# A change to a kernel

A Trainium2 kernel in raw Bass. Each change is traced through the code before it is run; then its result is given, and at the end why.

## The inputs

From the reference program:

~~~python
kernel_name = 'mk_conv_attn_hybrid_d2_conv_nchw128_r2_6cfd5d'
~~~

The reference program's inputs, by name, type and shape:

~~~text
x: float32 [2, 64, 32, 32]
L0_conv_Wq: float32 [64, 64]
L0_conv_bq: float32 [64]
L0_conv_Wk: float32 [64, 64]
L0_conv_bk: float32 [64]
L0_conv_Wv: float32 [64, 64]
L0_conv_bv: float32 [64]
L0_conv_Wo: float32 [64, 64]
L0_conv_bo: float32 [64]
L0_conv_gn_w: float32 [64]
L0_conv_gn_b: float32 [64]
L1_attn_v_matrix: float32 [4, 8, 1, 64, 64]
L1_attn_q_matrix: float32 [4, 8, 1, 64, 64]
L1_ffn_router_w: float32 [64, 8]
L1_ffn_router_b: float32 [8]
L1_ffn_expert_w: float32 [8, 64, 64]
L1_ffn_expert_b: float32 [8, 64]
~~~

## The kernel

This version passes the check below. Parts that the changes do not touch are left out, as marked.

~~~python
from contextlib import ExitStack
import concourse.bass as bass
from concourse import mybir
ALU = mybir.AluOpType
ACT = mybir.ActivationFunctionType
AX_X = mybir.AxisListType.X
F32 = mybir.dt.float32
BF16 = mybir.dt.bfloat16
U32 = mybir.dt.uint32
P = 128
B = 2
C = 64
N = 1024
H = 8
DH = C // H
HG = 4
NG = H // HG
NH = 512
HALVES = N // NH
TT = N // P
QB = 256
QT = QB // P
BLOCKS = [(b, g, qb) for b in range(B) for g in range(NG) for qb in range(N // QB)]
UNITS = TT * len(BLOCKS)
PAIRS = HG // 2
VW = 32
LAYERS = 4
NHEAD = 8
E = 8
SCALE = float(DH) ** -0.5
EPS = 1e-5
# ... lines 32 to 35 left out
MAX_ROW = 96
SCORE_ROWS = MAX_ROW + 3
LEAD = 15
PV_LAG = 3
# ... lines 40 to 52 stand in the diff
        def sem(name):
            return ctx.enter_context(nc.semaphore(name))
        parts_dram = nc.dram_tensor("parts_scratch", (B, STORED, P, N), BF16, kind="Internal").ap()
        max_dram = nc.dram_tensor("max_scratch", (len(BLOCKS), 3 * HG * QT, P), BF16, kind="Internal").ap()
        psum = ctx.enter_context(nc.psum_tensor("psum", [P, 8, 512], F32))
        cen2 = psum[:, 2:6, :].rearrange("p a (h n) -> p (a h) n", h=2)
        x_sb = sb("x_sb", [P, N])
        wqk_sb = sb("wqk_sb", [P, B, P])
        wv_sb = sb("wv_sb", [P, P])
# ... lines 62 to 74 stand in the diff
        ident_bf = cbf_sb[:, 0, :]
        select = cbf_sb[:, 1:, :]
        part = [sb(f"part{i}", [P, B, N], BF16) for i in range(3)]
        rest = sb("rest", [P, B, N])
        warm = sb("warm", [P, 2])
        qop = sb("qop", [P, B, H, N], BF16)
# ... lines 81 to 86 left out
        probs = sb("probs", [P, P_RING, HG, QB])
        o_sb = sb("o_sb", [P, 2, QB])
        rden = sb("rden", [P, 2, QT, HG])
        attn = sb("attn", [P, TT, B, C])
# ... lines 91 to 111 stand in the diff
        tt_f = sb("tt_f", [P, P])
        cen_rw = sb("cen_rw", [P, P + B * E])
        lg = sb("lg", [P, TT * B, E])
        lg2 = sb("lg2", [P, TT * B, E])
# ... lines 116 to 119 left out
        hot1 = sb("hot1", [P, TT * B, E])
        hot2 = sb("hot2", [P, TT * B, E])
        dlt = sb("dlt", [P, TT * B])
        ed = sb("ed", [P, TT * B])
        gate1 = sb("gate1", [P, TT * B])
        gate2 = sb("gate2", [P, TT * B])
        gates = sb("gates", [P, TT * B, E])
        gate_rest = sb("gate_rest", [P, TT * B, E])
        gate_part = sb("gate_part", [P, TT, P], BF16)
        gate_t = sb("gate_t", [P, N], BF16)
        expb_part = sb("expb_part", [P, 3, P], BF16)
        expb_rest = sb("expb_rest", [P, P])
# ... lines 132 to 148 stand in the diff
            if 0 <= v < UNITS:
                blk, k = divmod(v, TT)
                jobs.append(("max", blk, k // QT, k % QT))
            if v >= TT + 2 and (v - 2) % TT == 0 and (v - 2) // TT <= len(BLOCKS):
                jobs.append(("max_t", (v - 2) // TT - 1, 0, 0))
# ... lines 154 to 159 stand in the diff
            return max(r for r, job in enumerate(SLOT_JOBS) if job[:2] == (kind, blk)) + 1
        block = ctx.enter_context(nc.Block())
        @block.sync
        def _(sp):
            sp.dma_start(x_sb[:], x).then_inc(S["in_x"], 16)
            sp.dma_start(cols_sb[:], cols).then_inc(S["in_qk"], 16)
            sp.dma_start(wqk_sb[:], wqk).then_inc(S["in_qk"], 16)
            sp.dma_start(wv_sb[:], wv).then_inc(S["in_v"], 16)
            sp.dma_start(bv_sb[:], bv_row).then_inc(S["in_v"], 16)
            sp.dma_start(cbf_sb[:], cbf.rearrange("p (a n) -> p a n", n=P)).then_inc(S["in_c"], 16)
            sp.dma_start(kop[MAX_ROW:SCORE_ROWS, :, :, :], ones).then_inc(S["in_c"], 16)
            sp.wait_ge(S["zeroed_q"], 1)
            sp.wait_ge(S["zeroed_k"], 1)
# ... lines 173 to 201 left out
            sp.dma_start(consts_sb[:], consts[:, 0:6 * P].rearrange("p (a n) -> p a n", n=P)).then_inc(S["in_ident"], 16)
            store_parts(1)
            max_rows(2)
            operands(1, 0)
            max_rows(3)
            operands(1, 1)
# ... lines 208 to 218 stand in the diff
                sp.wait_ge(S["out_done"], c + 1)
                sp.dma_start(out[:, c * NH:(c + 1) * NH], res[:, c * NH:(c + 1) * NH]).then_inc(S["out_written"], 16)
            sp.wait_ge(S["out_written"], 32)
        @block.tensor
        def _(pe):
# ... lines 224 to 230 left out
            for t in range(TT):
                last = nc.tensor.matmul(psum[:, 2 + t // 4, (t % 4) * P:(t % 4 + 1) * P], x_sb[:, t * P:(t + 1) * P],
# ... lines 233 to 235 left out
            def fill_slot(job):
                kind, blk, j, t = job
                r = slot[0]
                slot[0] += 1
                if r >= 2:
                    pe.wait_ge(S["slot_free"], r - 1)
                b, g, qb = BLOCKS[blk]
                if kind == "max":
# ... lines 244 to 248 left out
                    for c in range(2):
                        last = nc.tensor.matmul(psum[:, 2 * (r % 2) + c, :], q,
                                                kop[0:MAX_ROW, b, g * HG + j, c * NH:(c + 1) * NH], start=True, stop=True)
                elif kind == "max_t":
                    pe.wait_ge(S["max_split"], blk + 1)
# ... lines 254 to 259 stand in the diff
                    for q in range(QT):
                        last = nc.tensor.transpose(psum[:, 2 * (r % 2), q * P:(q + 1) * P],
                                                   o_sb[:, blk % 2, q * P:(q + 1) * P], ident)
                last.then_inc(S["slot_full"], 1)
            def scores(u, pair):
                blk, mt = divmod(u, TT)
                b, g, qb = BLOCKS[blk]
                s = PAIRS * u + pair
                if mt == 0 and pair == 0:
                    pe.wait_ge(mrow_in[blk % 2], 16 * (blk // 2 + 1))
# ... lines 270 to 274 left out
                for i in range(2):
                    h = g * HG + 2 * pair + i
                    last = nc.tensor.matmul(psum[:, ST_BANKS[s % len(ST_BANKS)], i * QB:(i + 1) * QB],
# ... lines 278 to 280 left out
                last.then_inc(S["st_full"], 1)
            def values(u):
                blk, mt = divmod(u, TT)
                b, g, qb = BLOCKS[blk]
                pe.wait_ge(S["exp_done"], PAIRS * (u + 1))
                if mt == 0 and blk:
                    pe.wait_ge(S["o_copied"], blk)
                if u == 0:
                    pe.wait_ge(S["v_ready"], 1)
                for j in range(HG):
                    last = nc.tensor.matmul(psum[j * VW:(j + 1) * VW, PV_BANK, 0:QB], v_aug[:, mt, b, g * HG + j, :],
# ... lines 292 to 299 stand in the diff
                if jobs and not late:
                    fill_slot(jobs.pop(0))
                if 0 <= u < UNITS:
                    scores(u, 1)
                if jobs and not late:
                    fill_slot(jobs.pop(0))
                if 0 <= u - PV_LAG < UNITS:
# ... lines 307 to 331 stand in the diff
                pe.wait_ge(S["z_ready"], c + 1)
                for t in range(4 * c, 4 * c + 4):
                    last = nc.tensor.matmul(psum[:, 6, 0:P], z[:, t, :], z[:, t, :], start=t == 0, stop=t == TT - 1)
# ... lines 335 to 358 stand in the diff
                    nc.tensor.matmul(psum[:, 6, 0:P], gram[:], w_l[:], start=True, stop=True).then_inc(S["u_full"], 1)
                    nc.tensor.matmul(psum[:, 7, 0:P], w_l[:], tt_l[:] if l else ident,
                                     start=True, stop=True).then_inc(S["tt_full"], 1)
                    pe.wait_ge(S["u_ready"], l + 1)
                    nc.tensor.matmul(psum[:, 5, 0:P], w_l[:], u_l[:], start=True, stop=True).then_inc(S["gram_full"], 1)
                else:
                    nc.tensor.matmul(psum[:, 7, 0:P], tt_l[:], w_l[:], start=True, stop=True).then_inc(S["tt_full"], 1)
            pe.wait_ge(S["tt_ready"], LAYERS)
            pe.wait_ge(S["zt_ready"], 2)
# ... lines 368 to 371 left out
            for c in range(2):
                pe.wait_ge(S["t2_ready"], c + 1)
                for t in range(4 * c, 4 * c + 4):
                    last = nc.tensor.matmul(cen2[:, t, 0:P + B * E], t2[:, t * P:(t + 1) * P], cen_rw[:],
                                            start=True, stop=True, skip_group_check=True)
                last.then_inc(S["cen2_full"], 1)
            for c in range(2):
                pe.wait_ge(S["y_ready"], c + 1)
                for b in range(B):
                    for t in range(4 * c, 4 * c + 4):
                        last = nc.tensor.transpose(psum[:, YT_BANKS[2 * c + b], (t % 4) * P:(t % 4 + 1) * P],
                                                   y[:, t, b, :, :], ident)
# ... lines 384 to 412 stand in the diff
            def zero(op, b):
                return nc.gpsimd.memset(op[ZERO_FROM:MAX_ROW, b, :, :].bitcast(U32), 0)
            zero(kop, 0).then_inc(S["zeroed_k"], 1)
            pool.wait_ge(S["zeroed_k"], 1)
            nc.gpsimd.memset(v_aug[:], 0.0).then_inc(S["pool_chain"], 1)
            pool.wait_ge(S["pool_chain"], 1)
            nc.gpsimd.memset(v_aug[:, :, :, :, DH:DH + 1], 1.0).then_inc(S["zeroed_v"], 1)
            pool.wait_ge(S["zeroed_v"], 1)
            zero(kop, 1).then_inc(S["zeroed_k"], 1)
# ... lines 422 to 430 stand in the diff
                pool.wait_ge(S["pool_chain"], chain[0])
            split_done = {}
            def split(first, parts, rest_, last_inc):
                link(nc.gpsimd.tensor_copy(parts[0], first))
                link(nc.gpsimd.tensor_tensor(rest_, first, parts[0], ALU.subtract))
                link(nc.gpsimd.tensor_copy(parts[1], rest_))
                nc.gpsimd.tensor_tensor(parts[2], rest_, parts[1], ALU.subtract).then_inc(S[last_inc], 1)
                split_done[last_inc] = split_done.get(last_inc, 0) + 1
                pool.wait_ge(S[last_inc], split_done[last_inc])
            for blk in range(len(BLOCKS)):
                pool.wait_ge(S["slot_free"], jobs_until("max", blk))
                if blk >= 2:
                    pool.wait_ge(S["slot_free"], jobs_until("max_t", blk - 2))
                i = blk % 2
                split(negmax[:, i, :], [max_part[:, i, s, :] for s in range(3)], max_rest[:, i, :], "max_split")
                if blk == 0:
                    nc.gpsimd.memset(gate_part[:].bitcast(U32), 0).then_inc(S["gate_zeroed"], 1)
                    pool.wait_ge(S["gate_zeroed"], 1)
# ... lines 449 to 463 stand in the diff
            nc.scalar.activation(warm[:, 1:2], warm[:, 0:1], ACT.Exp).then_inc(S["warm"], 1)
            act.wait_ge(S["in_qk"], 32)
            for b in range(B):
                for hf in range(HALVES):
                    act.wait_ge(S["qk_full"], HALVES * b + hf + 1)
                    nc.scalar.activation(part[0][:, b, hf * NH:(hf + 1) * NH], psum[:, 4 + HALVES * b + hf, :],
                                         ACT.Identity, bias=cols_sb[:, 0:1]).then_inc(S["part_h"], 1)
                for hf in range(HALVES):
                    act.wait_ge(S["part_r"], HALVES * b + hf + 1)
                    nc.scalar.activation(part[1][:, b, hf * NH:(hf + 1) * NH], rest[:, b, hf * NH:(hf + 1) * NH],
                                         ACT.Copy).then_inc(S["part_m"], 1)
            for u in range(UNITS + PV_LAG + 1):
                if u < UNITS:
                    if u >= P_RING:
                        act.wait_ge(S["pv_done"], u - P_RING + 1)
                    for pair in range(PAIRS):
                        s = PAIRS * u + pair
                        act.wait_ge(S["st_full"], s + 1)
                        nc.scalar.activation(probs[:, u % P_RING, 2 * pair:2 * pair + 2, :],
                                             psum[:, ST_BANKS[s % len(ST_BANKS)], :].rearrange("p (i n) -> p i n", i=2),
                                             ACT.Exp, scale=SCALE).then_inc(S["exp_done"], 1)
                w = u - PV_LAG - (TT - 1)
                if w >= 0 and w % TT == 0:
                    blk = w // TT
                    act.wait_ge(S["pv_done"], TT * (blk + 1))
# ... lines 489 to 516 stand in the diff
                nc.scalar.activation(tt_l[:] if l < LAYERS - 1 else tt_f[:], psum[:, 7, 0:P],
                                     ACT.Copy).then_inc(S["tt_ready"], 1)
            for c in range(2):
# ... lines 520 to 535 stand in the diff
            chain = [0]
            def link(ins):
                chain[0] += 1
                ins.then_inc(S["dve_chain"], 1)
                dve.wait_ge(S["dve_chain"], chain[0])
            V.memset(warm[:], 0.0).then_inc(S["warm"], 1)
# ... lines 542 to 557 left out
            for t in range(TT):
                last = V.tensor_tensor(v_aug[:, t, :, :, 0:DH].rearrange("p b h d -> p (b h) d"),
# ... lines 560 to 562 left out
            for r, (kind, blk, j, t) in enumerate(SLOT_JOBS):
                bank = 2 * (r % 2)
# ... lines 565 to 567 left out
                if kind == "max":
                    if j == 0 and t == 0 and blk >= 2:
                        dve.wait_ge(S["max_split"], blk - 1)
                    V.tensor_reduce(negmax[:, i, j * QT + t:j * QT + t + 1],
                                    psum[:, bank:bank + 2, :].rearrange("p a n -> p (a n)"), AX_X, ALU.max,
                                    negate=True).then_inc(S["slot_free"], 1)
                elif kind == "max_t":
                    if blk >= 2:
# ... lines 576 to 581 stand in the diff
                    dst = attn[:, qb * QT:(qb + 1) * QT, b, g * HG * DH:(g + 1) * HG * DH]
# ... lines 583 to 604 stand in the diff
            for c in range(2):
# ... lines 606 to 632 stand in the diff
                    V.tensor_copy(u_l[:], psum[:, 6, 0:P]).then_inc(S["u_ready"], 1)
                    dve.wait_ge(S["gram_full"], l + 1)
                    V.tensor_copy(gram[:], psum[:, 5, 0:P]).then_inc(S["gram_ready"], 1)
            for c in range(2):
# ... lines 637 to 650 stand in the diff
            def over_tokens(v):
                return v[:].rearrange("p (o e) -> p o e", o=1).broadcast_to([P, G16, E])
            dve.wait_ge(S["in_rest"], 16 * IN_REST)
            V.tensor_tensor(lg[:].rearrange("p (t b) e -> p t b e", b=B),
                            cen2[:, :, P:P + B * E].rearrange("p t (b e) -> p t b e", b=B),
                            rstd[:].rearrange("p (t b o) -> p t b o", b=B, o=1).broadcast_to([P, TT, B, E]),
                            ALU.mult).then_inc(S["logits_read"], 1)
            dve.wait_ge(S["logits_read"], 1)
            link(V.tensor_tensor(lg[:], lg[:], over_tokens(rb_sb), ALU.add))
            def one_hot_of_largest(logits, largest, hot):
# ... lines 661 to 664 left out
                link(V.tensor_tensor(hot[:], over_tokens(weight_sb), over_e(pick), ALU.is_equal))
            one_hot_of_largest(lg, m1, hot1)
            link(V.scalar_tensor_tensor(out=lg2[:], in0=hot1[:], scalar=-3e38, in1=lg[:], op0=ALU.mult, op1=ALU.add))
# ... lines 668 to 679 stand in the diff
            gr = gate_rest[:].rearrange("p (t b) e -> p t (b e)", b=B)
            link(V.tensor_copy(gp[0], gf))
# ... lines 682 to 694 stand in the diff
            V.tensor_tensor(res[:, NH:], psum[:, MOE_BANKS[1], :], t2[:, NH:], ALU.add).then_inc(S["out_done"], 1)
def kernel(**inputs):
    import numpy as np
# ... lines 698 to 710 left out
    wqk = np.zeros((P, B, P), f32)
    for b in range(B):
        wqk[b * C:(b + 1) * C, b] = qk
# ... lines 714 to 723 stand in the diff
    expb[:3 * B * E] = np.tile(diag(get["ffn_expert_b"]), (3, 1))
    rb_row = np.broadcast_to(get["ffn_router_b"], (P, E))
    eye = np.eye(P, dtype=f32)
    group = C // 8
# ... lines 728 to 741 stand in the diff
    ones = np.ones((3, B, H, N), bf)
# ... lines 743 to 749 stand in the diff
        args.append(nc.dram_tensor(f"in_{name}", a.shape, mybir.dt.from_np(a.dtype), kind="ExternalInput").ap())
    args.append(nc.dram_tensor("out", (P, N), F32, kind="ExternalOutput").ap())
    conv_attn_hybrid_kernel(nc, *args)
    r = run_bass_kernel_spmd(nc, [arrays], core_ids=[0])
    return r.results[0]["out"].reshape(B, C, 32, 32)
~~~

## The check

Each version is built for the chip and then run in the instruction-level simulator with its race detector on. The run must end, and the outputs must be finite and agree with the reference within bounds. A version can fail by a data race, a semaphore race, a deadlock, NaN or inf, wrong values, a read of memory that it has not written, or a refusal by the build. The simulator fills memory that was never written with NaN and refuses most reads of bytes that still belong to an earlier tile. The race detector takes semaphore waits and drains, with what follows from them, as order. Queue order serves between TensorE's matmuls and transposes, except in the row-tile case below; on another engine it does not order a compute instruction's write after an earlier compute instruction's read, whatever the distance. It also counts as data races, when nothing orders them, two engines on one PSUM bank and 32-partition quadrant, reads included; two matmuls from different row tiles of one tiling mode into one bank and quadrant; and two Pool instructions in which different Q7 cores both read or both write the same 16 partitions, the cores being counted from each operand's start partition. A wait on an engine's compute instruction covers its earlier compute instructions. Most reads of SBUF or PSUM bytes last written under another tensor's name are refused, padding included.

## Change 1, to the kernel above

~~~diff
--- before.py
+++ after.py
@@ -40,13 +40,19 @@
 ST_BANKS = (4, 5, 6)
 PV_BANK = 7
 P_RING = 8
-IN_REST = 9
+IN_REST = 10
+PROJ_BANKS = (1, 3)
+CEN_BANKS = (0, 2)
 YT_BANKS = (6, 7, 0, 1)
-GB_BANKS = (3, 4, 5, 0)
+GT_BANKS = (2, 5)
+GB_BANKS = (3, 4, 5, 0, 1)
 MOE_BANKS = (6, 7)
-GB_LAG = 3
-MOE = [(c, b, k) for c in range(2) for b in range(B) for k in range(E // 2)]
-def conv_attn_hybrid_kernel(nc, x, wqk, wv, wo, cols, bv_row, vt, qt, router, expw, expb, rb_row, consts, cbf, ones, out):
+GB_LAG = 4
+MOE = [(c, b, k) for c in range(2) for k in range(E // 2) for b in range(B)]
+BY_POOL = [i for i in range(len(MOE)) if i % 3 == 1]
+BY_DVE = [i for i in range(len(MOE)) if i not in BY_POOL]
+SCALED = 6
+def conv_attn_hybrid_kernel(nc, x, wqk, wv, wo, cols, bv_row, vt, q_pairs, router, expw, expb, rb_row, consts, cbf, ones, out):
     with ExitStack() as ctx:
         def sb(name, shape, dt=F32):
             return ctx.enter_context(nc.sbuf_tensor(name, shape, dt))
@@ -62,13 +68,14 @@
         wo_sb = sb("wo_sb", [P, P])
         cols_sb = sb("cols_sb", [P, 4])
         bv_sb = sb("bv_sb", [P, P])
-        vt_sb = sb("vt_sb", [P, LAYERS, NHEAD * C])
-        qt_sb = sb("qt_sb", [P, LAYERS * NHEAD, P])
+        vt_sb = sb("vt_sb", [P, LAYERS, 2, NHEAD // 2 * C])
+        q_pair = sb("q_pair", [P, LAYERS, NHEAD // 2, C])
         rw_sb = sb("rw_sb", [P, B * E])
         expw_sb = sb("expw_sb", [P, E // 2, C])
         expb_sb = sb("expb_sb", [P, P])
         rb_sb = sb("rb_sb", [P, E])
         consts_sb = sb("consts_sb", [P, 6, P])
+        eye2_sb = sb("eye2_sb", [P, C])
         ident, centre, neg_avg, avg, diag_mask, ident_n = (consts_sb[:, i, :] for i in range(6))
         weight_sb = sb("weight_sb", [P, E])
         cbf_sb = sb("cbf_sb", [P, 1 + B * E // 2, P], BF16)
@@ -91,21 +98,23 @@
         spare_q = qop[:].rearrange("p b h n -> p (b h n)").bitcast(F32)
         y = spare_q[:, 0:2 * N].rearrange("p (t b u c) -> p t b u c", t=TT, b=B, u=2)
         yt2 = spare_q[:, 2 * N:4 * N].rearrange("p (b n) -> p b n", b=B)
-        scaled = spare_q[:, 4 * N:6 * N].rearrange("p (i n) -> p i n", n=NH)
-        res = spare_q[:, 6 * N:7 * N]
+        res = spare_q[:, 4 * N:5 * N]
+        scaled = spare_q[:, 5 * N:5 * N + SCALED * NH].rearrange("p (i n) -> p i n", n=NH)
         spare = probs[:].rearrange("p u j n -> p (u j n)").rearrange("p (a n) -> p a n", n=N)
-        attn_t, proj, aff, t1, z_t, t2 = (spare[:, i, :] for i in range(6))
+        aff, t1, z_t, t2 = (spare[:, i, :] for i in range(4))
+        gate_copy = spare[:, 4, :].rearrange("p (i n) -> p i n", n=NH)
         z, sq = (spare[:, i, :].rearrange("p (t c) -> p t c", c=P) for i in (6, 7))
+        attn_t = sb("attn_t", [P, N])
         bn = sb("bn", [P, 2, 6])
         mv = sb("mv", [P, 2])
-        neg_mean, diff, dev, grstd, gain, shift = (sb(n, [P, 1]) for n in ("neg_mean", "diff", "dev", "grstd", "gain", "shift"))
+        neg_mean, mean_b, diff, dev, grstd, gain, shift = (sb(n, [P, 1]) for n in ("neg_mean", "mean_b", "diff", "dev", "grstd", "gain", "shift"))
         ssq = sb("ssq", [P, TT * B])
         rstd = sb("rstd", [P, TT * B])
         var_eps = sb("var_eps", [P, TT * B])
-        gvar_eps = sb("gvar_eps", [P, 1])
-        minus_half = sb("minus_half", [P, TT * B])
+        root = sb("root", [P, TT * B])
+        newton = sb("newton", [P, TT * B])
         gram = sb("gram", [P, P])
-        gv = sb("gv", [P, NHEAD, C])
+        gv = sb("gv", [P, B, NHEAD // 2, C])
         w_l = sb("w_l", [P, P])
         u_l = sb("u_l", [P, P])
         tt_l = sb("tt_l", [P, P])
@@ -132,17 +141,18 @@
         names = (
             "warm in_x in_qk in_c in_v in_ident in_rest zeroed_q zeroed_q1 zeroed_k zeroed_v v_ready qk_full part_h part_r part_m part_l v_full "
             "slot_full slot_free st_full exp_done pv_done o_copied out_written pool_chain max_split max_out "
-            "dve_chain at_full at_sb0 at_sb1 wo_full proj_ready crw_full crw_ready mean_ready mean_full dev_ready var_full "
+            "dve_chain proj_full crw_full crw_ready mean_ready mean_full dev_ready var_full "
             "aff_ready affine_done t1_ready cen1_full sq1_ready z_ready gram0_full zt_full zt_ready gv_full gv_act gv_dve "
             "m_full w_ready u_full u_ready tt_full tt_ready gram_full gram_ready attn2_full t2_ready cen2_full sq2_ready "
             "y_ready yt_full yt_ready logits_read delta_ready exp2_ready gates_ready gate_zeroed gate_split gt_full "
-            "gt_ready vareps_ready rstd_ready gb_full scaled_ready moe_done out_done expb_split").split()
+            "gt_ready var_ready root_ready rstd_ready gt_ready2 gb_full gb_copied scaled_dve scaled_pool moe_done out_done expb_split").split()
         S = {n: sem(n) for n in names}
         ops_ready = [[sem(f"ops_ready{b}{g}") for g in range(NG)] for b in range(B)]
         mrow_in = [sem(f"mrow_in{i}") for i in range(2)]
         N_OPS = 2 * PARTS
         parts_out = [sem(f"parts_out{b}") for b in range(B)]
         jobs_at = {}
+        EARLY = TT * (len(BLOCKS) - 2) + PV_LAG + 3
         for u in range(-LEAD, UNITS + 8):
             v = u + LEAD
             jobs = []
@@ -154,6 +164,10 @@
             w = u - PV_LAG - 1
             if w >= TT and w % TT == 0 and w // TT <= len(BLOCKS):
                 jobs.append(("out_t", w // TT - 1, 0, 0))
+            if u == EARLY:
+                jobs.append(("attn_t", 0, 0, 0))
+            if u == UNITS + PV_LAG + 2:
+                jobs.append(("attn_t", 1, 0, 0))
             jobs_at[u] = jobs
         SLOT_JOBS = [j for u in range(-LEAD, UNITS + 8) for j in jobs_at[u]]
         def jobs_until(kind, blk):
@@ -208,11 +222,12 @@
             max_rows(4)
             for at, source in ((weight_sb[:], consts[:, 6 * P:6 * P + E]), (cen_rw[:, 0:P], consts[:, P:2 * P]),
                                (rw_sb[:], router), (wo_sb[:], wo), (expw_sb[:], expw), (expb_sb[:], expb),
-                               (rb_sb[:], rb_row)):
+                               (rb_sb[:], rb_row),
+                               (eye2_sb[:], consts[:, 6 * P + E:])):
                 sp.dma_start(at, source).then_inc(S["in_rest"], 16)
             max_rows(5)
             sp.dma_start(vt_sb[:], vt).then_inc(S["in_rest"], 16)
-            sp.dma_start(qt_sb[:], qt).then_inc(S["in_rest"], 16)
+            sp.dma_start(q_pair[:], q_pairs).then_inc(S["in_rest"], 16)
             for i in range(6, len(BLOCKS)):
                 max_rows(i)
             for c in range(2):
@@ -254,6 +269,11 @@
                     pe.wait_ge(S["in_c"], 32)
                     dst = psum[0:3 * HG * QT, 2 * (r % 2), 0:P // 2].bitcast(BF16)
                     last = nc.tensor.transpose(dst, max_part[:, blk % 2, :, :], ident_bf)
+                elif kind == "attn_t":
+                    pe.wait_ge(S["slot_free"], r)
+                    for q in range(TT // 2):
+                        last = nc.tensor.transpose(psum[:, 2 * (r % 2), q * P:(q + 1) * P],
+                                                   attn[:, blk * TT // 2 + q, :, :], ident)
                 else:
                     pe.wait_ge(S["o_copied"], blk + 1)
                     pe.wait_ge(S["in_ident"], 16)
@@ -292,8 +312,16 @@
                                             probs[:, u % P_RING, j, :], start=mt == 0, stop=mt == TT - 1,
                                             skip_group_check=True)
                 last.then_inc(S["pv_done"], 1)
+            def project(c):
+                pe.wait_ge(S["slot_free"], jobs_until("attn_t", c))
+                if c == 0:
+                    pe.wait_ge(S["in_rest"], 16 * IN_REST)
+                nc.tensor.matmul(psum[:, PROJ_BANKS[c], :], wo_sb[:], attn_t[:, c * NH:(c + 1) * NH],
+                                 start=True, stop=True).then_inc(S["proj_full"], 1)
             for u in range(-LEAD, UNITS + 8):
                 jobs = list(jobs_at[u])
+                if u == EARLY + 2:
+                    project(0)
                 late = len(jobs_at.get(u - 1, ())) > 1
                 if 0 <= u < UNITS:
                     scores(u, 0)
@@ -307,25 +335,16 @@
                     values(u - PV_LAG)
                 while jobs:
                     fill_slot(jobs.pop(0))
-            pe.wait_ge(S["in_rest"], 16 * IN_REST)
-            pe.wait_ge(S["slot_free"], len(SLOT_JOBS))
-            for t in range(TT):
-                last = nc.tensor.transpose(psum[:, t // 4, (t % 4) * P:(t % 4 + 1) * P], attn[:, t, :, :], ident)
-                if t % 4 == 3:
-                    last.then_inc(S["at_full"], 1)
+            project(1)
             nc.tensor.matmul(psum[:, 6, 0:B * E], centre, rw_sb[:], start=True, stop=True).then_inc(S["crw_full"], 1)
-            for c in range(2):
-                pe.wait_ge(S[f"at_sb{c}"], 1)
-                nc.tensor.matmul(psum[:, 2 + c, :], wo_sb[:], attn_t[:, c * NH:(c + 1) * NH],
-                                 start=True, stop=True).then_inc(S["wo_full"], 1)
             pe.wait_ge(S["mean_ready"], 1)
-            nc.tensor.matmul(psum[:, 4, 0:1], neg_avg, mv[:, 0:1], start=True, stop=True).then_inc(S["mean_full"], 1)
+            nc.tensor.matmul(psum[:, 4, 0:1], neg_avg, mean_b[:], start=True, stop=True).then_inc(S["mean_full"], 1)
             pe.wait_ge(S["dev_ready"], 1)
             nc.tensor.matmul(psum[:, 5, 0:1], avg, dev[:], start=True, stop=True).then_inc(S["var_full"], 1)
             for c in range(2):
                 pe.wait_ge(S["t1_ready"], c + 1)
                 for t in range(4 * c, 4 * c + 4):
-                    last = nc.tensor.matmul(psum[:, c, (t % 4) * P:(t % 4 + 1) * P], t1[:, t * P:(t + 1) * P], centre,
+                    last = nc.tensor.matmul(psum[:, CEN_BANKS[c], (t % 4) * P:(t % 4 + 1) * P], t1[:, t * P:(t + 1) * P], centre,
                                             start=True, stop=True, skip_group_check=True)
                 last.then_inc(S["cen1_full"], 1)
             for c in range(2):
@@ -335,24 +354,24 @@
             last.then_inc(S["gram0_full"], 1)
             for c in range(2):
                 for t in range(4 * c, 4 * c + 4):
-                    last = nc.tensor.transpose(psum[:, 2 + c, (t % 4) * P:(t % 4 + 1) * P], z[:, t, :], ident)
+                    last = nc.tensor.transpose(psum[:, PROJ_BANKS[c], (t % 4) * P:(t % 4 + 1) * P], z[:, t, :], ident)
                 last.then_inc(S["zt_full"], 1)
             for l in range(LAYERS):
                 pe.wait_ge(S["gram_ready"], l + 1)
                 if l:
                     pe.wait_ge(S["tt_ready"], l)
-                for c in range(2):
-                    nc.tensor.matmul(psum[:, (7, 5)[c], 0:NHEAD * C // 2], gram[:],
-                                     vt_sb[:, l, c * NHEAD * C // 2:(c + 1) * NHEAD * C // 2],
-                                     start=True, stop=True).then_inc(S["gv_full"], 1)
-                nc.tensor.matmul(psum[:, 4, 0:P], ident_n, ident, start=True, stop=False)
-                for j in range(NHEAD):
-                    if j == 0:
-                        pe.wait_ge(S["gv_act"], l + 1)
-                    if j == NHEAD // 2:
-                        pe.wait_ge(S["gv_dve"], l + 1)
-                    last = nc.tensor.matmul(psum[:, 4, 0:P], qt_sb[:, l * NHEAD + j, :],
-                                            gv[:, j:j + 1, :].broadcast_to([P, B, C]), start=False, stop=j == NHEAD - 1)
+                for b in range(B):
+                    for odd in range(2):
+                        last = nc.tensor.matmul(psum[odd * C:(odd + 1) * C, (7, 5)[b], 0:NHEAD // 2 * C],
+                                                gram[:, b * C:(b + 1) * C], vt_sb[:, l, odd, :],
+                                                start=True, stop=True, skip_group_check=True)
+                    last.then_inc(S["gv_full"], 1)
+                nc.tensor.matmul(psum[:, 4, 0:C], ident_n, eye2_sb[:], start=True, stop=False, skip_group_check=True)
+                for b in range(B):
+                    pe.wait_ge(S[("gv_act", "gv_dve")[b]], l + 1)
+                    for k in range(NHEAD // 2):
+                        last = nc.tensor.matmul(psum[b * C:(b + 1) * C, 4, 0:C], q_pair[:, l, k, :], gv[:, b, k, :],
+                                                start=False, stop=k == NHEAD // 2 - 1, skip_group_check=True)
                 last.then_inc(S["m_full"], 1)
                 pe.wait_ge(S["w_ready"], l + 1)
                 if l < LAYERS - 1:
@@ -384,29 +403,39 @@
                     last.then_inc(S["yt_full"], 1)
             pe.wait_ge(S["gate_split"], 1)
             pe.wait_ge(S["logits_read"], 1)
-            for t in range(TT):
-                last = nc.tensor.transpose(psum[:, 2, t * P // 2:(t + 1) * P // 2].bitcast(BF16), gate_part[:, t, :],
-                                           ident_bf)
-            last.then_inc(S["gt_full"], 1)
+            for c in range(2):
+                for t in range(TT // 2):
+                    last = nc.tensor.transpose(psum[:, GT_BANKS[c], t * P // 2:(t + 1) * P // 2].bitcast(BF16),
+                                               gate_part[:, c * TT // 2 + t, :], ident_bf)
+                last.then_inc(S["gt_full"], 1)
             pe.wait_ge(S["gt_ready"], 1)
+            pe.wait_ge(S["gt_ready2"], 1)
             pe.wait_ge(S["expb_split"], 1)
             pe.wait_ge(S["yt_ready"], 4)
-            for c in range(2):
-                for s in range(3):
-                    nc.tensor.matmul(psum[:, MOE_BANKS[c], :], expb_part[:, s, :], gate_t[:, c * NH:(c + 1) * NH],
-                                     start=s == 0, stop=False, skip_group_check=True)
             for i in range(len(MOE) + GB_LAG):
                 if i < len(MOE):
                     c, b, k = MOE[i]
-                    if i >= len(GB_BANKS):
-                        pe.wait_ge(S["scaled_ready"], i - len(GB_BANKS) + 1)
+                    r = i - len(GB_BANKS)
+                    if r in BY_DVE:
+                        pe.wait_ge(S["scaled_dve"], BY_DVE.index(r) + 1)
+                    elif r >= 0:
+                        pe.wait_ge(S["gb_copied"], BY_POOL.index(r) + 1)
                     nc.tensor.matmul(psum[:, GB_BANKS[i % len(GB_BANKS)], :], select[:, b * (E // 2) + k, :],
                                      gate_t[:, c * NH:(c + 1) * NH], start=True, stop=True).then_inc(S["gb_full"], 1)
-                if i >= GB_LAG:
-                    c, b, k = MOE[i - GB_LAG]
-                    pe.wait_ge(S["scaled_ready"], i - GB_LAG + 1)
+                r = i - GB_LAG
+                if r >= 0:
+                    c, b, k = MOE[r]
+                    if b == 0 and k == 0:
+                        for s in range(3):
+                            nc.tensor.matmul(psum[:, MOE_BANKS[c], :], expb_part[:, s, :],
+                                             gate_t[:, c * NH:(c + 1) * NH], start=s == 0, stop=False,
+                                             skip_group_check=True)
+                    if r in BY_DVE:
+                        pe.wait_ge(S["scaled_dve"], BY_DVE.index(r) + 1)
+                    else:
+                        pe.wait_ge(S["scaled_pool"], BY_POOL.index(r) + 1)
                     nc.tensor.matmul(psum[b * C:(b + 1) * C, MOE_BANKS[c], :], expw_sb[:, k, :],
-                                     scaled[:, (i - GB_LAG) % 4, :], start=False, stop=k == E // 2 - 1,
+                                     scaled[:, r % SCALED, :], start=False, stop=k == E // 2 - 1,
                                      skip_group_check=True).then_inc(S["moe_done"], 1)
         @block.gpsimd
         def _(pool):
@@ -422,9 +451,7 @@
             pool.wait_ge(S["zeroed_k"], 2)
             zero(qop, 1).then_inc(S["zeroed_q1"], 1)
             pool.wait_ge(S["zeroed_q1"], 1)
-            nc.gpsimd.memset(minus_half[:], -0.5).then_inc(S["pool_chain"], 1)
-            pool.wait_ge(S["pool_chain"], 2)
-            chain = [2]
+            chain = [1]
             def link(ins):
                 chain[0] += 1
                 ins.then_inc(S["pool_chain"], 1)
@@ -449,15 +476,16 @@
                 if blk == 10:
                     pool.wait_ge(S["in_rest"], 16 * IN_REST)
                     split(expb_sb[:], [expb_part[:, s, :] for s in range(3)], expb_rest[:], "expb_split")
-            for i in range(5):
-                pool.wait_ge(S["vareps_ready"], i + 1)
-                r = slice(8 * ((i - 1) % 2), 8 * ((i - 1) % 2) + 8)
-                if i == 0:
-                    ins = nc.gpsimd.tensor_tensor(grstd[:], gvar_eps[:], minus_half[:, 0:1], ALU.pow)
-                else:
-                    ins = nc.gpsimd.tensor_tensor(rstd[:, r], var_eps[:, r], minus_half[:, r], ALU.pow)
-                ins.then_inc(S["rstd_ready"], 1)
-                pool.wait_ge(S["rstd_ready"], i + 1)
+            for n, i in enumerate(BY_POOL):
+                c, b, k = MOE[i]
+                pool.wait_ge(S["gb_copied"], n + 1)
+                if i >= SCALED:
+                    pool.wait_ge(S["moe_done"], i - SCALED + 1)
+                if n == 0:
+                    pool.wait_ge(S["yt_ready"], 4)
+                nc.gpsimd.tensor_tensor(scaled[:, i % SCALED, :], gate_copy[:, n % 2, :],
+                                        yt2[:, b, c * NH:(c + 1) * NH], ALU.mult).then_inc(S["scaled_pool"], 1)
+                pool.wait_ge(S["scaled_pool"], n + 1)
         @block.scalar
         def _(act):
             act.wait_ge(S["warm"], 1)
@@ -489,28 +517,28 @@
                     if blk >= 2:
                         act.wait_ge(S["slot_free"], jobs_until("out_t", blk - 2))
                     nc.scalar.activation(o_sb[:, blk % 2, :], psum[:, PV_BANK, 0:QB], ACT.Copy).then_inc(S["o_copied"], 1)
-            act.wait_ge(S["at_full"], 1)
-            nc.scalar.activation(attn_t[:, 0:NH], psum[:, 0, :], ACT.Copy).then_inc(S["at_sb0"], 1)
+            nc.scalar.activation(warm[:, 1:2], warm[:, 0:1], ACT.Sqrt).then_inc(S["warm"], 1)
             act.wait_ge(S["crw_full"], 1)
             nc.scalar.activation(cen_rw[:, P:], psum[:, 6, 0:B * E], ACT.Copy).then_inc(S["crw_ready"], 1)
-            for c in range(2):
-                act.wait_ge(S["wo_full"], c + 1)
-                nc.scalar.activation(proj[:, c * NH:(c + 1) * NH], psum[:, 2 + c, :], ACT.Identity,
-                                     bias=cols_sb[:, 1:2]).then_inc(S["proj_ready"], 1)
+            def roots(i, n):
+                act.wait_ge(S["var_ready"], i + 1)
+                nc.scalar.activation(root[:, 0:n], var_eps[:, 0:n], ACT.Sqrt).then_inc(S["root_ready"], 1)
+            roots(0, 1)
             act.wait_ge(S["aff_ready"], 1)
             for c in range(2):
-                nc.scalar.activation(aff[:, c * NH:(c + 1) * NH], proj[:, c * NH:(c + 1) * NH], ACT.Identity,
+                nc.scalar.activation(aff[:, c * NH:(c + 1) * NH], psum[:, PROJ_BANKS[c], :], ACT.Identity,
                                      bias=shift[:], scale=gain[:]).then_inc(S["affine_done"], 1)
             for c in range(2):
                 act.wait_ge(S["cen1_full"], c + 1)
-                nc.scalar.activation(sq[:, 4 * c:4 * c + 4, :], psum[:, c, :].rearrange("p (t c) -> p t c", t=4),
+                nc.scalar.activation(sq[:, 4 * c:4 * c + 4, :], psum[:, CEN_BANKS[c], :].rearrange("p (t c) -> p t c", t=4),
                                      ACT.Square).then_inc(S["sq1_ready"], 1)
+            roots(1, TT * B)
             for c in range(2):
                 act.wait_ge(S["zt_full"], c + 1)
-                nc.scalar.activation(z_t[:, c * NH:(c + 1) * NH], psum[:, 2 + c, :], ACT.Copy).then_inc(S["zt_ready"], 1)
+                nc.scalar.activation(z_t[:, c * NH:(c + 1) * NH], psum[:, PROJ_BANKS[c], :], ACT.Copy).then_inc(S["zt_ready"], 1)
             for l in range(LAYERS):
                 act.wait_ge(S["gv_full"], 2 * l + 1)
-                nc.scalar.activation(gv[:, 0:NHEAD // 2, :],
+                nc.scalar.activation(gv[:, 0, :, :],
                                      psum[:, 7, 0:NHEAD * C // 2].rearrange("p (j c) -> p j c", c=C),
                                      ACT.Copy).then_inc(S["gv_act"], 1)
                 act.wait_ge(S["tt_full"], l + 1)
@@ -520,16 +548,33 @@
                 act.wait_ge(S["cen2_full"], c + 1)
                 nc.scalar.activation(sq[:, 4 * c:4 * c + 4, :], cen2[:, 4 * c:4 * c + 4, 0:P],
                                      ACT.Square).then_inc(S["sq2_ready"], 1)
+            roots(2, TT * B)
+            def normalise(c):
+                act.wait_ge(S["logits_read"], 1)
+                for t in range(4 * c, 4 * c + 4):
+                    for b in range(B):
+                        last = nc.scalar.activation(y[:, t, b, :, :],
+                                                    cen2[:, t:t + 1, b * C:(b + 1) * C].broadcast_to([P, 2, C]), ACT.Copy,
+                                                    scale=rstd[:, t * B + b:t * B + b + 1])
+                last.then_inc(S["y_ready"], 1)
+            normalise(0)
+            act.wait_ge(S["delta_ready"], 1)
+            nc.scalar.activation(ed[:], dlt[:], ACT.Exp).then_inc(S["exp2_ready"], 1)
+            normalise(1)
             for i in range(4):
                 c, b = divmod(i, 2)
                 act.wait_ge(S["yt_full"], i + 1)
                 nc.scalar.activation(yt2[:, b, c * NH:(c + 1) * NH], psum[:, YT_BANKS[i], :],
                                      ACT.Copy).then_inc(S["yt_ready"], 1)
-                if i == 1:
-                    act.wait_ge(S["delta_ready"], 1)
-                    nc.scalar.activation(ed[:], dlt[:], ACT.Exp).then_inc(S["exp2_ready"], 1)
             act.wait_ge(S["gt_full"], 1)
-            nc.scalar.activation(gate_t[:], psum[:, 2, :].bitcast(BF16), ACT.Copy).then_inc(S["gt_ready"], 1)
+            nc.scalar.activation(gate_t[:, 0:NH], psum[:, GT_BANKS[0], 0:NH // 2].bitcast(BF16),
+                                 ACT.Copy).then_inc(S["gt_ready"], 1)
+            for n, i in enumerate(BY_POOL):
+                act.wait_ge(S["gb_full"], i + 1)
+                if n >= 2:
+                    act.wait_ge(S["scaled_pool"], n - 1)
+                nc.scalar.activation(gate_copy[:, n % 2, :], psum[:, GB_BANKS[i % len(GB_BANKS)], :],
+                                     ACT.Copy).then_inc(S["gb_copied"], 1)
         @block.vector
         def _(dve):
             V = nc.vector
@@ -576,6 +621,10 @@
                         dve.wait_ge(mrow_in[i], 16 * (blk // 2))
                     V.tensor_copy(max_row[:, i, :], psum[0:3 * HG * QT, bank, 0:P // 2].bitcast(BF16)
                                   ).then_inc(S["slot_free"], 1)
+                elif kind == "attn_t":
+                    V.tensor_copy(attn_t[:, blk * NH:(blk + 1) * NH], psum[:, bank, :]).then_inc(S["slot_free"], 1)
+                    dve.wait_ge(S["proj_full"], blk + 1)
+                    link(V.bn_stats(bn[:, blk, :], psum[:, PROJ_BANKS[blk], :]))
                 else:
                     o = psum[:, bank, 0:QT * P].rearrange("p (t j v) -> p t j v", t=QT, j=HG)
                     link(V.reciprocal(rden[:, i, :, :], o[:, :, :, DH]))
@@ -583,22 +632,25 @@
                     V.tensor_tensor(dst.rearrange("p t (j d) -> p t j d", j=HG), o[:, :, :, 0:DH],
                                     rden[:, i, :, :].rearrange("p t (j o) -> p t j o", o=1).broadcast_to([P, QT, HG, DH]),
                                     ALU.mult).then_inc(S["slot_free"], 1)
-            dve.wait_ge(S["at_full"], 2)
-            V.tensor_copy(attn_t[:, NH:], psum[:, 1, :]).then_inc(S["at_sb1"], 1)
-            for c in range(2):
-                dve.wait_ge(S["proj_ready"], c + 1)
-                last = V.bn_stats(bn[:, c, :], proj[:, c * NH:(c + 1) * NH])
-            link(last)
-            V.bn_aggr(mv[:], bn[:].rearrange("p a b -> p (a b)")).then_inc(S["mean_ready"], 1)
+            link(V.bn_aggr(mv[:], bn[:].rearrange("p a b -> p (a b)")))
+            V.tensor_tensor(mean_b[:], mv[:, 0:1], cols_sb[:, 1:2], ALU.add).then_inc(S["mean_ready"], 1)
             dve.wait_ge(S["mean_full"], 1)
             dve.wait_ge(S["mean_ready"], 1)
-            link(V.tensor_copy(neg_mean[:], psum[:, 4, 0:1]))
-            link(V.tensor_tensor(diff[:], mv[:, 0:1], neg_mean[:], ALU.add))
+            link(V.tensor_tensor(diff[:], psum[:, 4, 0:1], mean_b[:], ALU.add))
             V.scalar_tensor_tensor(out=dev[:], in0=diff[:], scalar=diff[:], in1=mv[:, 1:2], op0=ALU.mult,
                                    op1=ALU.add).then_inc(S["dev_ready"], 1)
+            link(V.tensor_tensor(neg_mean[:], psum[:, 4, 0:1], cols_sb[:, 1:2], ALU.add))
+            def reciprocal_root(i, variance, scale, out, n):
+                v, y0, w = var_eps[:, 0:n], root[:, 0:n], newton[:, 0:n]
+                V.tensor_scalar(v, variance, scale, EPS, ALU.mult, ALU.add).then_inc(S["var_ready"], 1)
+                dve.wait_ge(S["var_ready"], i + 1)
+                dve.wait_ge(S["root_ready"], i + 1)
+                link(V.reciprocal(y0, y0))
+                link(V.tensor_tensor(w, y0, y0, ALU.mult))
+                link(V.scalar_tensor_tensor(out=w, in0=w, scalar=-0.5, in1=v, op0=ALU.mult, op1=ALU.mult))
+                return V.scalar_tensor_tensor(out=out, in0=w, scalar=1.5, in1=y0, op0=ALU.add, op1=ALU.mult)
             dve.wait_ge(S["var_full"], 1)
-            V.tensor_scalar(gvar_eps[:], psum[:, 5, 0:1], EPS, None, ALU.add).then_inc(S["vareps_ready"], 1)
-            dve.wait_ge(S["rstd_ready"], 1)
+            link(reciprocal_root(0, psum[:, 5, 0:1], 1.0, grstd[:], 1))
             link(V.tensor_tensor(gain[:], grstd[:], cols_sb[:, 2:3], ALU.mult))
             V.scalar_tensor_tensor(out=shift[:], in0=neg_mean[:], scalar=gain[:], in1=cols_sb[:, 3:4], op0=ALU.mult,
                                    op1=ALU.add).then_inc(S["aff_ready"], 1)
@@ -606,27 +658,30 @@
                 dve.wait_ge(S["affine_done"], c + 1)
                 V.tensor_tensor(t1[:, c * NH:(c + 1) * NH], aff[:, c * NH:(c + 1) * NH], x_sb[:, c * NH:(c + 1) * NH],
                                 ALU.add).then_inc(S["t1_ready"], 1)
-            def rstd_of(c, norm):
-                r = slice(8 * c, 8 * c + 8)
-                link(V.tensor_reduce(ssq[:, r], sq[:, 4 * c:4 * c + 4, :].rearrange("p t (b c) -> p (t b) c", b=B), AX_X,
-                                     ALU.add))
-                V.tensor_scalar(var_eps[:, r], ssq[:, r], 1.0 / C, EPS, ALU.mult, ALU.add).then_inc(S["vareps_ready"], 1)
-                dve.wait_ge(S["rstd_ready"], 2 + 2 * norm + c)
-                return rstd[:, r].rearrange("p (t b o) -> p t b o", b=B, o=1)
-            for c in range(2):
-                dve.wait_ge(S["sq1_ready"], c + 1)
-                r = rstd_of(c, 0)
+            def token_rstd(norm):
+                for c in range(2):
+                    dve.wait_ge(S[f"sq{norm}_ready"], c + 1)
+                    last = V.tensor_reduce(ssq[:, 8 * c:8 * c + 8],
+                                           sq[:, 4 * c:4 * c + 4, :].rearrange("p t (b c) -> p (t b) c", b=B), AX_X,
+                                           ALU.add)
+                link(last)
+                return reciprocal_root(norm, ssq[:], 1.0 / C, rstd[:], TT * B)
+            link(token_rstd(1))
+            for c in range(2):
                 V.tensor_tensor(z[:, 4 * c:4 * c + 4, :].rearrange("p t (b c) -> p t b c", b=B),
-                                psum[:, c, :].rearrange("p (t b c) -> p t b c", b=B, c=C),
-                                r.broadcast_to([P, 4, B, C]), ALU.mult).then_inc(S["z_ready"], 1)
+                                psum[:, CEN_BANKS[c], :].rearrange("p (t b c) -> p t b c", b=B, c=C),
+                                rstd[:, 8 * c:8 * c + 8].rearrange("p (t b o) -> p t b o", b=B, o=1)
+                                .broadcast_to([P, 4, B, C]), ALU.mult).then_inc(S["z_ready"], 1)
             dve.wait_ge(S["gram0_full"], 1)
             V.tensor_tensor(gram[:], psum[:, 6, 0:P], diag_mask, ALU.mult).then_inc(S["gram_ready"], 1)
             for l in range(LAYERS):
                 dve.wait_ge(S["gv_full"], 2 * l + 2)
-                V.tensor_copy(gv[:, NHEAD // 2:, :],
+                V.tensor_copy(gv[:, 1, :, :],
                               psum[:, 5, 0:NHEAD * C // 2].rearrange("p (j c) -> p j c", c=C)).then_inc(S["gv_dve"], 1)
                 dve.wait_ge(S["m_full"], l + 1)
-                V.scalar_tensor_tensor(out=w_l[:], in0=psum[:, 4, 0:P], scalar=1.0 / (N * NHEAD), in1=diag_mask,
+                V.scalar_tensor_tensor(out=w_l[:].rearrange("p (b c) -> p b c", b=B),
+                                       in0=psum[:, 4:5, 0:C].broadcast_to([P, B, C]), scalar=1.0 / (N * NHEAD),
+                                       in1=diag_mask.rearrange("p (b c) -> p b c", b=B),
                                        op0=ALU.mult, op1=ALU.mult).then_inc(S["w_ready"], 1)
                 if l < LAYERS - 1:
                     dve.wait_ge(S["u_full"], l + 1)
@@ -637,14 +692,8 @@
                 dve.wait_ge(S["attn2_full"], c + 1)
                 V.tensor_tensor(t2[:, c * NH:(c + 1) * NH], psum[:, c, :], t1[:, c * NH:(c + 1) * NH],
                                 ALU.add).then_inc(S["t2_ready"], 1)
-            for c in range(2):
-                dve.wait_ge(S["sq2_ready"], c + 1)
-                r = rstd_of(c, 1)
-                for dup in range(2):
-                    last = V.tensor_tensor(y[:, 4 * c:4 * c + 4, :, dup, :],
-                                           cen2[:, 4 * c:4 * c + 4, 0:P].rearrange("p t (b c) -> p t b c", b=B),
-                                           r.broadcast_to([P, 4, B, C]), ALU.mult)
-                last.then_inc(S["y_ready"], 1)
+            token_rstd(2).then_inc(S["rstd_ready"], 1)
+            dve.wait_ge(S["rstd_ready"], 1)
             G16 = TT * B
             def over_e(v):
                 return v[:].rearrange("p (a o) -> p a o", o=1).broadcast_to([P, G16, E])
@@ -668,12 +717,11 @@
             one_hot_of_largest(lg2, m2, hot2)
             V.tensor_tensor(dlt[:], m2[:], m1[:], ALU.subtract).then_inc(S["delta_ready"], 1)
             dve.wait_ge(S["exp2_ready"], 1)
+            V.tensor_tensor(hot2[:], hot2[:], over_e(ed), ALU.mult)
             link(V.tensor_scalar(gate1[:], ed[:], 1.0, None, ALU.add))
+            V.tensor_tensor(gates[:], hot1[:], hot2[:], ALU.add)
             link(V.reciprocal(gate1[:], gate1[:]))
-            link(V.tensor_tensor(gate2[:], ed[:], gate1[:], ALU.mult))
-            link(V.tensor_tensor(hot1[:], hot1[:], over_e(gate1), ALU.mult))
-            link(V.tensor_tensor(hot2[:], hot2[:], over_e(gate2), ALU.mult))
-            link(V.tensor_tensor(gates[:], hot1[:], hot2[:], ALU.add))
+            link(V.tensor_tensor(gates[:], gates[:], over_e(gate1), ALU.mult))
             dve.wait_ge(S["gate_zeroed"], 1)
             gp = [gate_part[:, :, s * B * E:(s + 1) * B * E] for s in range(3)]
             gf = gates[:].rearrange("p (t b) e -> p t (b e)", b=B)
@@ -682,13 +730,16 @@
             link(V.tensor_tensor(gr, gf, gp[0], ALU.subtract))
             link(V.tensor_copy(gp[1], gr))
             V.tensor_tensor(gp[2], gr, gp[1], ALU.subtract).then_inc(S["gate_split"], 1)
-            for i, (c, b, k) in enumerate(MOE):
+            dve.wait_ge(S["gt_full"], 2)
+            V.tensor_copy(gate_t[:, NH:], psum[:, GT_BANKS[1], 0:NH // 2].bitcast(BF16)).then_inc(S["gt_ready2"], 1)
+            for n, i in enumerate(BY_DVE):
+                c, b, k = MOE[i]
                 dve.wait_ge(S["gb_full"], i + 1)
-                if i >= 4:
-                    dve.wait_ge(S["moe_done"], i - 3)
-                V.tensor_tensor(scaled[:, i % 4, :], psum[:, GB_BANKS[i % len(GB_BANKS)], :],
-                                yt2[:, b, c * NH:(c + 1) * NH], ALU.mult).then_inc(S["scaled_ready"], 1)
-                if i == len(MOE) // 2 + GB_LAG:
+                if i >= SCALED:
+                    dve.wait_ge(S["moe_done"], i - SCALED + 1)
+                V.tensor_tensor(scaled[:, i % SCALED, :], psum[:, GB_BANKS[i % len(GB_BANKS)], :],
+                                yt2[:, b, c * NH:(c + 1) * NH], ALU.mult).then_inc(S["scaled_dve"], 1)
+                if i == len(MOE) - 3:
                     dve.wait_ge(S["moe_done"], len(MOE) // 2)
                     V.tensor_tensor(res[:, 0:NH], psum[:, MOE_BANKS[0], :], t2[:, 0:NH], ALU.add).then_inc(S["out_done"], 1)
             dve.wait_ge(S["moe_done"], len(MOE))
@@ -714,10 +765,9 @@
     cols = np.stack([by_channel(get["bq"], get["bk"])[:, 0]] + [np.tile(get[n], B) for n in ("bo", "gn_w", "gn_b")], 1)
     bv_row = np.broadcast_to(np.tile(get["bv"], B), (P, P))
     v, q = get["attn_v_matrix"][:, :, 0], get["attn_q_matrix"][:, :, 0]
-    vt = np.tile(v.transpose(3, 0, 1, 2).reshape(C, LAYERS, NHEAD * C), (B, 1, 1))
-    qt = np.zeros((P, LAYERS * NHEAD, P), f32)
-    for b in range(B):
-        qt[b * C:(b + 1) * C, :, b * C:(b + 1) * C] = q.transpose(3, 0, 1, 2).reshape(C, LAYERS * NHEAD, C)
+    by_parity = v.reshape(LAYERS, NHEAD // 2, 2, C, C)
+    vt = np.tile(by_parity.transpose(4, 0, 2, 1, 3).reshape(C, LAYERS, 2, NHEAD // 2 * C), (B, 1, 1, 1))
+    q_pairs = q.reshape(LAYERS, NHEAD // 2, 2, C, C).transpose(2, 4, 0, 1, 3).reshape(P, LAYERS, NHEAD // 2, C)
     cen_r = diag(get["ffn_router_w"])
     expw = get["ffn_expert_w"].reshape(E // 2, 2 * C, C).transpose(1, 0, 2)
     expb = np.zeros((P, P), f32)
@@ -728,14 +778,12 @@
     avg = np.kron(np.eye(P // group), np.full((group, group), 1.0 / group)).astype(f32)
     centre = eye - diag(np.full((C, C), 1.0 / C, f32))
     consts = np.concatenate([eye, centre, -avg, avg, diag(np.ones((C, C), f32)), eye * (N * NHEAD),
-                             np.broadcast_to(np.arange(E, 0, -1, dtype=f32), (P, E))], 1)
+                             np.broadcast_to(np.arange(E, 0, -1, dtype=f32), (P, E)), np.tile(np.eye(C, dtype=f32), (B, 1))], 1)
     select = np.zeros((P, B * E // 2, P), f32)
     for s in range(3):
         for b in range(B):
             for e in range(E):
                 select[(s * B + b) * E + e, b * (E // 2) + e // 2, (e % 2) * C:(e % 2 + 1) * C] = 1
-    from concourse import mybir as mb
-    bf = mb.dt.np(mb.dt.bfloat16) if hasattr(mb.dt, "np") else None
     import ml_dtypes
     bf = ml_dtypes.bfloat16
     cbf = np.concatenate([eye.astype(bf), select.reshape(P, -1).astype(bf)], 1)
@@ -743,7 +791,7 @@
     nc = bacc.Bacc("TRN2", target_bir_lowering=False, num_devices=1)
     arrays, args = {}, []
     for name, a in dict(x=x, wqk=wqk, wv=diag(get["Wv"].T.copy()), wo=diag(get["Wo"].T.copy()), cols=cols, bv_row=bv_row, vt=vt,
-                        qt=qt, router=cen_r, expw=expw, expb=expb, rb_row=rb_row, consts=consts, cbf=cbf,
+                        q_pairs=q_pairs, router=cen_r, expw=expw, expb=expb, rb_row=rb_row, consts=consts, cbf=cbf,
                         ones=ones).items():
         a = np.ascontiguousarray(a)
         arrays[f"in_{name}"] = a
~~~

### Trace

1. Hunks in the diff's order.
 - Constants: `IN_REST` 10, `PROJ_BANKS` (1,3), `CEN_BANKS` (0,2), `GT_BANKS` (2,5), five `GB_BANKS`, `GB_LAG` 4, `MOE` reordered, `BY_POOL`/`BY_DVE`, `SCALED` 6.
 - Buffers: `vt_sb`, `q_pair`, `eye2_sb`, own `attn_t`, moved `res`/`scaled`, `gate_copy`, `root`, `newton`, `mean_b`, `gv` by batch.
 - Semaphores renamed; `attn_t` slot jobs at `EARLY` and `UNITS + PV_LAG + 2`.
 - SP: eye2 and q_pairs loads.
 - PE: `attn_t` fill, `project`, centred banks, paired heads, split gate transpose, MoE loop.
 - Pool: pow loop removed, MoE products added.
 - ACT: roots, affine from PSUM, `normalise`, `gb_copied`.
 - DVE: bn_stats from PSUM, Newton step, gates, MoE loop over `BY_DVE`.
 - Host: `vt`, `q_pairs`, `consts`.

2. Do the loads reach `16 * IN_REST`? The tuple now has 8 entries, plus `vt` and `q_pairs`: 10. This matches.

3. Does the `attn_t` job see finished tokens? There are 16 blocks, so EARLY = 8·14+6 = 118. The out_t of block 13 falls at u=116 (w=112). Tokens 0..3 need qb 0 and 1, whose last blocks are 12 and 13. `pe.wait_ge(S["slot_free"], r)` waits for every earlier slot. The second job at u=133 follows out_t 15 at u=132. Both hold.

4. Can `project(0)` at u=120 collide or block? Bank 1 belonged to max slots; the last of them is at v=127, u=112, and `slot_free` covers its reader. Later slots touch only bank 0 or 2. DVE copies, increments `slot_free`, then waits `proj_full` 1. From DVE, PE needs only that `slot_free` before projecting, so there is no cycle. `bn_stats` reads bank 1 after `proj_full`.

5. Bias moved out of `proj`: `mean_b` = mean + bo, bank 4 holds minus the group mean, and `diff` is their sum. `neg_mean` = bank 4 + bo, so `shift` carries (bo − mean)·gain. The affine result is unchanged. The `link` on `neg_mean` covers its reader.

6. Newton step: root r gives y0 = 1/r, w = −0.5·v·y0², out = (w+1.5)·y0, which is right. WAR on `root`: ACT's second write waits `var_ready` 2, and DVE reached that after linking the previous use. For `var_eps`, the DVE rewrite follows `root_ready`. The extra increment on `warm` comes after ACT's only wait on it, and the older write of `warm[:,1:2]` is covered through `exp_done`, PE and back via `slot_free`.

7. Centred banks 0 and 2: ACT squares both, then DVE multiplies after both `sq1_ready` and `root_ready` 2. Banks 1 and 3 take the z transposes after `t1_ready`, which stands behind `affine_done`. No two engines meet there.

8. Paired heads. Out of `gram[:, b*C:(b+1)*C]` [128,64] and `vt_sb` [128,256] comes a 64×256 block at partition 0 or 64: legal. Bank 7 goes to ACT, bank 5 to DVE, one `gv_full` per b, so 2l+1 and 2l+2 are right. Bank 4 opens with a 128-partition `start=True` over columns 0:64, which sets the bits in all four quadrants; the two 64-row groups then accumulate. The host layout puts parity·64 + last dim on partitions for `q_pairs`, and the output slices at `odd * C` put parity·64 on partitions for `gv`. `w_l` spreads the 64 columns over both batches and masks them.

9. `normalise` reads banks 2 to 5 after `logits_read`, which follows `rstd_ready` on DVE. The gate transposes into banks 2 and 5 come after both `y_ready`. Exp sits between the two halves, and DVE's `delta_ready` waits on no `y_ready`, so there is no cycle.

10. Gates: the unlinked write of `hot2` is covered by the next `link` on `gate1`, the unlinked `gates` by the `link` on reciprocal. The value is (hot1 + hot2·ed)/(1+ed), as wanted.

11. Space: `spare_q` has 8192 floats; `scaled` ends at 5·1024 + 6·512 = 8192, exactly inside. `qt_sb` gave back 16 KiB against 4 + 4 KiB added.

12. MoE, PE side. `len(MOE)` = 2·4·2 = 16. `BY_POOL` = 1,4,7,10,13; `BY_DVE` = 0,2,3,5,6,8,9,11,12,14,15. At i=5, r=0 waits `scaled_dve` 1; at i=6, r=1 waits `gb_copied` 1; at i=15, r=10 waits `gb_copied` 4. Slot i%6 waits `moe_done` i−5, which PE issues at trip i−2. ACT's ring of two waits `scaled_pool` n−1. Banks and rings close.

13. MoE, DVE side: which trip writes the first half of `res`? The guard is `if i == len(MOE) - 3:`, i.e. i == 13, inside `for n, i in enumerate(BY_DVE)`. 13 % 3 = 1, so 13 belongs to `BY_POOL`, and the DVE loop goes 12, 14, 15. The guard never holds. The add into `res[:, 0:NH]` and its `out_done` increment are never emitted.

14. Consequences. `out_done` is incremented once only, by the final add for `res[:, NH:]`. SP's loop waits `out_done` c+1: c=0 passes on that single increment, c=1 needs 2 and nothing supplies it. SP stops there for ever; `out_written` reaches 16, not 32.

15. Does something else speak up earlier? The c=0 store does go out, reading `res[:, 0:NH]`, bytes of `qop` at float offset 4096 onward. Those hold old query operands in lower rows; for partitions 99 to 127 no printed line writes them. ZERO_FROM and part of the operand code are left out, so whether this copy of NaN fill is refused on its own is open. The missing increment is certain.

16. Weighing: everything else traced closes. The missing trip 13 is unconditional and leaves SP waiting for a second `out_done`. The stale or unwritten store is the rival symptom, possible as NaN or an unwritten read before the stall is noticed. The forecast is a hang.

Verdict before the run: it deadlocks (chance of passing: 3 in 100).

### Result

The version read memory that it had not written, or went out of bounds.

~~~text
RuntimeError: Attempt to read data for sbuf tensor qop (id: 27) accessed memory that's partially uninitialized
~~~

## Trying a fix

Steps 13 to 15 found this fault. Trip 13 belongs to `BY_POOL`, so DVE never fills `res[:, 0:NH]`; the only `out_done` releases SP's c=0 store. The message's `qop` is the buffer under `res`, and its partially uninitialized bytes show before the stall of step 14.

~~~diff
--- before.py
+++ after.py
@@ -740,5 +740,5 @@
                 V.tensor_tensor(scaled[:, i % SCALED, :], psum[:, GB_BANKS[i % len(GB_BANKS)], :],
                                 yt2[:, b, c * NH:(c + 1) * NH], ALU.mult).then_inc(S["scaled_dve"], 1)
-                if i == len(MOE) - 3:
+                if i == len(MOE) - 2:
                     dve.wait_ge(S["moe_done"], len(MOE) // 2)
                     V.tensor_tensor(res[:, 0:NH], psum[:, MOE_BANKS[0], :], t2[:, 0:NH], ALU.add).then_inc(S["out_done"], 1)
~~~

Trip 14 is in `BY_DVE`, so the first add is emitted once, and `out_done` reaches 2. Its wait for `moe_done` 8 is already met: trip 14 waits for 9 before its product. The first eight `MOE` entries are all c = 0, so bank 6 is finished and PE then accumulates only into bank 7. No space or other count changes. What remains is a value or race fault that the aborted run hid. Chance of passing: 88 in 100.

The patched version passed the check.

The run confirms that giving the first add a trip that DVE runs ends the unwritten read, and that both `out_done` waits are met; the patched version was not run on a chip. The patch cures the fault and adds no order: trip 14 already waits for `moe_done` 9. It gives up only the named place, since the add now follows product 14. The guard is still counted from `len(MOE)`, not from `BY_DVE`.

## Why change 1 failed

The rule, from the stated check, is that a version can fail by a read of memory that it has not written. Before the change, `for i, (c, b, k) in enumerate(MOE)` ran every trip, so the guard `i == len(MOE) // 2 + GB_LAG`, then 11, was always met.

By the code, a chip would be harmed: it would store stale bytes as the first half, then SP would wait for a second `out_done` that nothing supplies (not run).

The trace in hindsight. Steps 13 and 14 found the cause and counted it correctly. What fell short is the open question in step 15 and the ranking in step 16. Step 15 wrote that "for partitions 99 to 127 no printed line writes them", then left "whether this copy of NaN fill is refused on its own" open. The check settles that: it fails "a read of memory that it has not written".

Step 14 had already let the c = 0 wait pass on the single increment. The store is therefore issued before `sp.wait_ge(S["out_done"], c + 1)` asks for 2. Step 16 forecast the hang and called the read "the rival symptom", though the read stands earlier on the same queue. Step 15 had the place right: `res[:, 0:NH]` lies exactly on `qop[:, 1, 0, :]`, whose operand rows end at `SCORE_ROWS`, 99. The message names only `qop`, and part of the operand code is left out, so the exact partitions are inferred. The patched version passed with that guard alone changed, so the check sees no second fault behind it.

To carry over. When a loop is narrowed to a subset of its indices, check that every `if i == constant` in its body whose work is still needed names a member. If a write and its increment vanish, follow the shared semaphore to the first waiter it lets through too early before forecasting a hang.
